# A change to a kernel

A Trainium2 kernel in Tile for eight cores. Each change is traced through the code before it is run; then its result is given, and at the end why.

## The inputs

From the reference program:

~~~python
kernel_name = 'mk_adj_preln_d2_adj_r2_8d61be'
~~~

The reference program's inputs, by name, type and shape, before any split over the cores:

~~~text
x: bfloat16 [4096, 128]
adj: bfloat16 [4096, 4096]
L0_gnn_W: bfloat16 [128, 128]
L0_gnn_attn_src: bfloat16 [1, 128]
L0_gnn_attn_dst: bfloat16 [1, 128]
L1_gnn_gat_W: bfloat16 [3, 128, 128]
L1_gnn_gat_a: bfloat16 [3, 256, 1]
L1_gnn_edge_Wih: bfloat16 [384, 128]
L1_gnn_edge_Whh: bfloat16 [384, 128]
L1_gnn_edge_bih: bfloat16 [384]
L1_gnn_edge_bhh: bfloat16 [384]
L1_gnn_node_Wih: bfloat16 [384, 128]
L1_gnn_node_Whh: bfloat16 [384, 128]
L1_gnn_node_bih: bfloat16 [384]
L1_gnn_node_bhh: bfloat16 [384]
~~~

## The kernel

This version passes the check below.

~~~python
import math
from contextlib import ExitStack
import concourse.bass as bass
from concourse import mybir
F32 = mybir.dt.float32
BF = mybir.dt.bfloat16
I32 = mybir.dt.int32
I16 = mybir.dt.int16
A = mybir.ActivationFunctionType
O = mybir.AluOpType
AX = mybir.AxisListType
NT = 32
GROUPS = [list(range(8))]
ROWS = ("core_a", "core_b", "hbm")
KAPPA = 1.9921875
MAGIC = 12582912.0
LOG2E = 1.4426950408889634
def input_shard_spec():
    return {"x": (ROWS, None), "adj": (ROWS, None)}
def kernel(tc, ins, outs):
    nc = tc.nc
    out = outs[0]
    with tc.sbuf_pool(name="const", bufs=1) as cp, tc.sbuf_pool(name="work", bufs=2) as wp, tc.psum_pool(
        name="psa", bufs=1
    ) as pa_:
        def sb(shape, dt, name):
            return cp.tile(shape, dt, name=name)
        W1 = 132
        W2 = 130
        rall = sb([128, 8, 4], BF, "rall")
        all1 = sb([128, 8, 4 * W1], BF, "all1")
        call = sb([128, 8, 24], BF, "call")
        all2 = sb([128, 8, 4 * W2], BF, "all2")
        all3 = sb([128, 8, 12], F32, "all3")
        allo = [sb([128, 8, 256], BF, f"allo{h}") for h in range(2)]
        dsts = [rall[:], all1[:], call[:], all2[:], all3[:], allo[0][:], allo[1][:]]
        with tc.collective(replica_groups=GROUPS, shared_outs=dsts, sems=len(dsts)) as cc:
            body(tc, nc, ins, out, sb, wp, pa_, cc, W1, W2, rall, all1, call, all2, all3, allo)
def body(tc, nc, ins, out, sb, wp, pa_, cc, W1, W2, rall, all1, call, all2, all3, allo):
    qn = [0]
    sems = list(cc.sems)
    def ps(shape, dt=F32):
        qn[0] = (qn[0] + 1) % 4
        return pp.tile(shape, dt, name="q", tag=f"q{qn[0]}", bufs=1)
    stage = ExitStack()
    pp = stage.enter_context(tc.psum_pool(name="psq", bufs=1))
    def psacc(shape=(128, 512), dt=F32):
        return [pa_.tile(list(shape), dt, name="acc", tag=f"a{b}", bufs=1) for b in range(4)]
    def allgather(dst, src):
        recv = sems.pop(0)
        inc = cc.remote_dma_broadcast_einops(dst, src, remote_sem=recv, repeat="R p f -> S p R f")
        cc.wait_inc(recv, inc, acquire=[dst])
    xs = sb([128, 4, 128], BF, "xs")
    nc.sync.dma_start(out=xs[:], in_=ins["x"].rearrange("(p b) f -> p b f", b=4))
    w0 = sb([128, 128], BF, "w0")
    asd = sb([128, 2], BF, "asd")
    nc.scalar.dma_start(out=asd[:, 0:1], in_=ins["L0_gnn_attn_src"].rearrange("a o -> o a"))
    nc.scalar.dma_start(out=asd[:, 1:2], in_=ins["L0_gnn_attn_dst"].rearrange("a o -> o a"))
    nc.sync.dma_start(out=w0[:], in_=ins["L0_gnn_W"][:, :])
    adjv = ins["adj"].rearrange("(p b) j -> p b j", b=4)
    V = [sb([128, 4, 1024], BF, f"V{c}") for c in range(4)]
    for c in range(2):
        nc.sync.dma_start(out=V[c][:], in_=adjv[:, :, c * 1024 : (c + 1) * 1024])
    warm = sb([1, 1], F32, "warm")
    nc.vector.memset(warm[:], 0.0)
    nc.scalar.activation(warm[:], warm[:], A.Exp)
    idf = sb([128, 128], F32, "idf")
    nc.gpsimd.memset(idf[:], 1.0)
    nc.gpsimd.affine_select(idf[:], idf[:], [[-1, 128]], O.is_equal, 0.0, base=0, channel_multiplier=1)
    idb = sb([128, 128], BF, "idb")
    nc.vector.tensor_copy(idb[:], idf[:])
    ones_b = sb([128, 128], BF, "ones_b")
    nc.vector.memset(ones_b[:], 1.0)
    mhalf = sb([128, 4], F32, "mhalf")
    nc.vector.memset(mhalf[:], -0.5)
    mine1 = sb([128, 4, W1], BF, "mine1")
    nc.gpsimd.memset(mine1[:, :, 128:W1], 0.0)
    mine3 = sb([128, 4, W2], BF, "mine3")
    nc.gpsimd.memset(mine3[:, :, 128:W2], 1.0)
    def bcast(ap, n):
        return ap.unsqueeze(2).to_broadcast([128, ap.shape[1], n])
    def ln_mean_var(src, nm):
        st = sb([128, 4, 6], F32, "st" + nm)
        mv = sb([128, 4, 2], F32, "mv" + nm)
        for b in range(4):
            nc.vector.bn_stats(st[:, b, :], src[:, b, :])
            nc.vector.bn_aggr(mv[:, b, :], st[:, b, :])
        return mv
    def ln_rstd(mv, nm):
        rstd = sb([128, 4], F32, "rstd" + nm)
        nc.gpsimd.tensor_scalar(rstd[:], mv[:, :, 1], 1e-5, None, O.add)
        nc.gpsimd.tensor_tensor(rstd[:], rstd[:], mhalf[:], O.pow)
        return rstd
    mv = ln_mean_var(xs, "0")
    xn = sb([128, 4, 128], BF, "xn")
    for b in range(4):
        nc.vector.tensor_scalar(xn[:, b, :], xs[:, b, :], mv[:, b, 0:1], 0.0, O.subtract, O.max)
    rstd = ln_rstd(mv, "0")
    pt = ps([128, 512], BF)
    for b in range(4):
        nc.tensor.transpose(pt[:, b * 128 : (b + 1) * 128], xn[:, b, :], idb[:])
    hT = sb([128, 512], BF, "hT")
    nc.vector.tensor_copy(hT[:], pt[:])
    pw = ps([128, 128], BF)
    nc.tensor.transpose(pw[:], w0[:], idb[:])
    w0T = sb([128, 128], BF, "w0T")
    nc.scalar.copy(w0T[:], pw[:])
    pu = ps([128, 2])
    nc.tensor.matmul(pu[:], lhsT=w0[:], rhs=asd[:], start=True, stop=True)
    ub = sb([128, 2], BF, "ub")
    nc.scalar.copy(ub[:], pu[:])
    pa = ps([128, 4, 2])
    for b in range(4):
        nc.tensor.matmul(pa[:, b, :], lhsT=hT[:, b * 128 : (b + 1) * 128], rhs=ub[:], start=True, stop=True)
    phw = ps([128, 4, 128])
    for b in range(4):
        nc.tensor.matmul(phw[:, b, :], lhsT=hT[:, b * 128 : (b + 1) * 128], rhs=w0T[:], start=True, stop=True)
    a = sb([128, 4, 2], F32, "a")
    nc.vector.tensor_tensor(a[:], pa[:], bcast(rstd[:], 2), O.mult)
    nc.vector.tensor_scalar(a[:], a[:], -40.0, 40.0, O.max, O.min)
    mine0 = sb([128, 4], BF, "mine0")
    nc.scalar.activation(mine0[:], a[:, :, 0], A.Exp, scale=-0.8)
    allgather(rall[:], mine0[:])
    rinv = rall[:].rearrange("p r b -> p (r b)")
    e1 = sb([128, 4], F32, "e1")
    nc.scalar.activation(e1[:], a[:, :, 0], A.Exp)
    e1r = sb([128, 4], F32, "e1r")
    nc.vector.tensor_tensor(e1r[:], e1[:], rstd[:], O.mult)
    nc.vector.tensor_tensor(mine1[:, 0:2, 0:128], phw[:, 0:2, :], bcast(e1r[:, 0:2], 128), O.mult)
    for b in range(2, 4):
        nc.scalar.activation(mine1[:, b, 0:128], phw[:, b, :], A.Copy, scale=e1r[:, b : b + 1])
    nc.scalar.copy(mine1[:, :, 128], e1[:])
    allgather(all1[:], mine1[:].rearrange("p b f -> p (b f)"))
    ext1 = all1[:].rearrange("p r (b f) -> p (r b) f", b=4)
    gcol = sb([128, 4], F32, "gcol")
    nc.scalar.activation(gcol[:], a[:, :, 1], A.Exp, scale=0.8)
    grep = sb([128, 4, 128], BF, "grep")
    nc.vector.tensor_copy(grep[:], bcast(gcol[:], 128))
    pg = ps([128, 512])
    for b in range(4):
        nc.tensor.matmul(pg[:, b * 128 : (b + 1) * 128], lhsT=grep[:, b, :], rhs=idb[:], start=True, stop=True)
    G = sb([128, 512], BF, "G")
    nc.vector.tensor_copy(G[:], pg[:])
    eps = sb([128, 4], F32, "eps")
    nc.scalar.activation(eps[:], a[:, :, 1], A.Exp, scale=-0.2)
    nc.gpsimd.tensor_scalar(eps[:], eps[:], 1e-8 * KAPPA, None, O.mult)
    xm1 = sb([128, 4, 128], F32, "xm1")
    nc.scalar.activation(xm1[:], xs[:], A.Copy, bias=-1.0)
    for c in range(2, 4):
        nc.gpsimd.tensor_copy(V[c][0:1, 0, 0:1], mine1[0:1, 3, 0:1])
        nc.sync.dma_start(out=V[c][:], in_=adjv[:, :, c * 1024 : (c + 1) * 1024])
    wts = sb([128, 5, 3, 128], BF, "wts")
    nc.gpsimd.tensor_copy(wts[0:1, :, 0, 0], mine1[0:1, 3, 0:5])
    gw = wts[:, 4, :, :]
    nc.sync.dma_start(out=gw, in_=ins["L1_gnn_gat_W"].rearrange("k f o -> f k o"))
    ga = sb([128, 3], BF, "ga")
    nc.sync.dma_start(out=ga[:], in_=ins["L1_gnn_gat_a"][:, 0:128, :].rearrange("k o one -> o (k one)"))
    wnat = {}
    for i, nm in enumerate(("node_Wih", "edge_Wih", "edge_Whh", "node_Whh")):
        wnat[nm] = wts[:, i, :, :]
        nc.sync.dma_start(out=wnat[nm], in_=ins["L1_gnn_" + nm].rearrange("(g p) f -> p g f", p=128))
    brow = {}
    for g in ("edge", "node"):
        brow[g] = sb([2, 512], BF, "brow_" + g)
        nc.gpsimd.memset(brow[g][:], 0.0)
        bi = ins[f"L1_gnn_{g}_bih"][:].unsqueeze(0)
        bh = ins[f"L1_gnn_{g}_bhh"][:].unsqueeze(0)
        nc.sync.dma_start(out=brow[g][0:1, 0:384], in_=bi)
        nc.sync.dma_start(out=brow[g][1:2, 0:256], in_=bh[:, 0:256])
        nc.sync.dma_start(out=brow[g][1:2, 384:512], in_=bh[:, 256:384])
    PT = sb([128, NT, 512], BF, "PT")
    Vt = [V[c][:].rearrange("p i (r q b) -> p i r b q", q=128, b=4) for c in range(4)]
    acc = psacc()
    for t0 in range(0, NT, 2):
        ptr = ps([128, 2, 512], BF)
        for tt in range(2):
            r, bb = divmod(t0 + tt, 4)
            for b in range(4):
                nc.tensor.transpose(ptr[:, tt, b * 128 : (b + 1) * 128], Vt[r // 2][:, b, r % 2, bb, :], idb[:])
        nc.scalar.activation(PT[:, t0 : t0 + 2, :], ptr[:], A.Copy, scale=KAPPA)
        mx = wp.tile([128, 2, 512], BF, name="mx", tag="mx", bufs=10)
        for tt in range(2):
            nc.vector.tensor_scalar(mx[:, tt, :], G[:], rinv[:, t0 + tt : t0 + tt + 1], None, O.max)
        if t0 % 8 == 2:
            for tt in range(2):
                nc.gpsimd.tensor_tensor(mx[:, tt, :], mx[:, tt, :], PT[:, t0 + tt, :], O.mult)
        else:
            nc.vector.tensor_tensor(mx[:], mx[:], PT[:, t0 : t0 + 2, :], O.mult)
        for tt in range(2):
            t = t0 + tt
            for b in range(4):
                nc.tensor.matmul(
                    acc[b][:, 0:129],
                    lhsT=mx[:, tt, b * 128 : (b + 1) * 128],
                    rhs=ext1[:, t, 0:129],
                    start=(t == 0),
                    stop=(t == NT - 1),
                )
    x1 = sb([128, 4, 128], F32, "x1")
    rd = sb([128, 4], F32, "rd")
    nrd = sb([128, 4], F32, "nrd")
    em = sb([128, 4, 128], F32, "em")
    o0 = sb([128, 4, 128], F32, "o0")
    for b in range(4):
        nc.vector.tensor_scalar(rd[:, b : b + 1], acc[b][:, 128:129], eps[:, b : b + 1], None, O.add)
    nc.vector.reciprocal(rd[:], rd[:])
    nc.vector.tensor_scalar(nrd[:], rd[:], -1.0, None, O.mult)
    st1 = sb([128, 4, 6], F32, "st1")
    mv1 = sb([128, 4, 2], F32, "mv1")
    h1 = sb([128, 4, 128], F32, "h1")
    h1Tf = sb([128, 512], F32, "h1Tf")
    pt32 = [ps([128, 256]) for _ in range(2)]
    for b in range(4):
        nc.scalar.activation(em[:, b, :], acc[b][:, 0:128], A.Relu, scale=nrd[:, b : b + 1])
        nc.scalar.activation(em[:, b, :], em[:, b, :], A.Exp, scale=-1.0)
        nc.gpsimd.tensor_tensor(em[:, b, :], em[:, b, :], xm1[:, b, :], O.add)
        nc.vector.tensor_scalar(o0[:, b, :], acc[b][:, 0:128], rd[:, b : b + 1], 0.0, O.mult, O.max)
        nc.vector.tensor_tensor(x1[:, b, :], o0[:, b, :], em[:, b, :], O.add)
        nc.vector.bn_stats(st1[:, b, :], x1[:, b, :])
        nc.vector.bn_aggr(mv1[:, b, :], st1[:, b, :])
        nc.vector.tensor_scalar(h1[:, b, :], x1[:, b, :], mv1[:, b, 0:1], 0.0, O.subtract, O.max)
        nc.tensor.transpose(pt32[b // 2][:, (b % 2) * 128 : (b % 2 + 1) * 128], h1[:, b, :], idf[:])
        if b % 2:
            nc.scalar.copy(h1Tf[:, (b - 1) * 128 : (b + 1) * 128], pt32[b // 2][:])
    rstd1 = ln_rstd(mv1, "1")
    rstdk = sb([128, 4], F32, "rstdk")
    nc.vector.tensor_scalar(rstdk[:], rstd1[:], 1.0 / KAPPA, None, O.mult)
    gwT = sb([128, 3, 128], BF, "gwT")
    pt = ps([128, 3, 128], BF)
    for k in range(3):
        nc.tensor.transpose(pt[:, k, :], gw[:, k, :], idb[:])
    nc.scalar.copy(gwT[:], pt[:])
    pv = ps([128, 3])
    for k in range(3):
        nc.tensor.matmul(pv[:, k : k + 1], lhsT=gwT[:, k, :], rhs=ga[:, k : k + 1], start=True, stop=True)
    v = sb([128, 3], F32, "v")
    nc.scalar.copy(v[:], pv[:])
    pc = ps([128, 4, 3])
    for b in range(4):
        nc.tensor.matmul(pc[:, b, :], lhsT=h1Tf[:, b * 128 : (b + 1) * 128], rhs=v[:], start=True, stop=True)
    cf = sb([128, 4, 3], F32, "cf")
    mine2 = sb([128, 4, 2, 3], BF, "mine2")
    nc.vector.tensor_tensor(cf[:], pc[:], bcast(rstdk[:], 3), O.mult)
    nc.vector.tensor_copy(mine2[:, :, 0, :], cf[:])
    nc.vector.tensor_tensor(mine2[:, :, 1, :], cf[:], mine2[:, :, 0, :], O.subtract)
    allgather(call[:], mine2[:].rearrange("p b c k -> p (b c k)"))
    c6 = call[:].rearrange("p r (b c) -> p (r b) c", b=4)
    for b in range(4):
        nc.scalar.activation(mine3[:, b, 0:128], h1[:, b, :], A.Copy, scale=rstd1[:, b : b + 1])
    allgather(all2[:], mine3[:].rearrange("p b f -> p (b f)"))
    ext2 = all2[:].rearrange("p r (b f) -> p (r b) f", b=4)
    pgw = psacc([128, 1024], BF)
    wT = {}
    for i, nm in enumerate(wnat):
        for k in range(3):
            nc.tensor.transpose(pgw[i][:, k * 128 : (k + 1) * 128], wnat[nm][:, k, :], idb[:])
        wT[nm] = sb([128, 384], BF, "T_" + nm)
        nc.scalar.copy(wT[nm][:], pgw[i][:, 0:384])
    U = sb([128, 3, 384], BF, "U")
    pgw = psacc()
    for k in range(3):
        nc.tensor.matmul(pgw[k][:, 0:384], lhsT=gwT[:, k, :], rhs=wT["node_Wih"][:], start=True, stop=True)
        nc.scalar.copy(U[:, k, :], pgw[k][:, 0:384])
    h1T = sb([128, 512], BF, "h1T")
    pth = pgw[3][:].bitcast(BF)
    for b in range(4):
        nc.tensor.transpose(pth[:, b * 128 : (b + 1) * 128], mine3[:, b, 0:128], idb[:])
    nc.scalar.copy(h1T[:], pth[:, 0:512])
    pid = nc.vector.partition_id()
    nid = sb([128, 128], BF, "nid")
    nc.vector.tensor_scalar(nid[:], idb[:], -1.0, 1.0, O.mult, O.add)
    dn = sb([128, 4], F32, "dn")
    djunk = sb([128, 128], BF, "djunk")
    for b in range(4):
        own = PT[:, bass.ds(pid * 4 + b, 1), b * 128 : (b + 1) * 128]
        nc.vector.scalar_tensor_tensor(
            djunk[:].unsqueeze(1), own, 1.0 / KAPPA, idb[:].unsqueeze(1), O.mult, O.mult, accum_out=dn[:, b : b + 1]
        )
        nc.vector.tensor_tensor(own, own, nid[:].unsqueeze(1), O.mult)
    id4 = idf[:].rearrange("p (g r) -> p g r", g=4)
    selz = sb([128, 3], F32, "selz")
    nc.vector.tensor_reduce(selz[:], id4[:, :, 0:6].rearrange("p g (c k) -> p k g c", k=3), AX.XY, O.add)
    selt = sb([128, 3], F32, "selt")
    nc.vector.tensor_reduce(selt[:], id4[:, :, 0:3].rearrange("p g k -> p k g"), AX.X, O.add)
    selb = sb([128, 3, 128], BF, "selb")
    nc.vector.tensor_copy(selb[:], bcast(selt[:], 128))
    zp = ps([128, 512])
    nc.vector.memset(zp[:], 0.0)
    for t in range(NT):
        g = t % 4
        nc.tensor.matmul(
            zp[32 * g : 32 * g + 6, :],
            lhsT=c6[:, t, :],
            rhs=PT[:, t, :],
            start=(t < 4),
            stop=(t >= NT - 4),
            tile_position=(0, 32 * g),
        )
    zs = sb([128, 512], F32, "zs")
    nc.vector.tensor_copy(zs[:], zp[:])
    pz = ps([128, 4, 3])
    for b in range(4):
        nc.tensor.matmul(pz[:, b, :], lhsT=zs[:, b * 128 : (b + 1) * 128], rhs=selz[:], start=True, stop=True)
    mine4 = sb([128, 12], F32, "mine4")
    nc.vector.tensor_copy(mine4[:], pz[:].rearrange("p b k -> p (b k)"))
    allgather(all3[:], mine4[:])
    zall = all3[:].rearrange("p r c -> p (r c)")
    tau = 32.0
    zc = sb([128, 96], F32, "zc")
    nc.vector.tensor_scalar(zc[:], zall, -1400.0, 1400.0, O.max, O.min)
    tz = sb([128, NT, 3], BF, "tz")
    nc.scalar.activation(tz[:].rearrange("p t k -> p (t k)"), zc[:], A.Exp, scale=1.0 / tau)
    tp_ = ps([128, 512])
    nc.vector.memset(tp_[:], 0.0)
    for t in range(NT):
        g = t % 4
        nc.tensor.matmul(
            tp_[32 * g : 32 * g + 3, :],
            lhsT=tz[:, t, :],
            rhs=PT[:, t, :],
            start=(t < 4),
            stop=(t >= NT - 4),
            tile_position=(0, 32 * g),
        )
    y = sb([128, 96], F32, "y")
    nc.vector.scalar_tensor_tensor(y[:], zc[:], 0.2, zc[:], O.mult, O.max)
    nc.vector.tensor_scalar(y[:], y[:], LOG2E, None, O.mult)
    ey = sb([128, 96], F32, "ey")
    nc.vector.tensor_scalar(ey[:], y[:], -0.5, None, O.add)
    nc.vector.tensor_scalar(ey[:], ey[:], MAGIC, None, O.add)
    nc.vector.tensor_scalar(ey[:], ey[:], MAGIC, None, O.subtract)
    nc.vector.tensor_tensor(y[:], y[:], ey[:], O.subtract)
    nc.scalar.activation(y[:], y[:], A.Exp, scale=math.log(2.0))
    nc.vector.tensor_scalar(ey[:], ey[:], 128.0, 126.0 * 128.0, O.mult, O.add)
    eb = sb([128, 96], F32, "eb")
    nc.vector.scalar_tensor_tensor(eb[:], y[:], 128.0, ey[:], O.mult, O.add)
    ts = sb([128, 512], BF, "ts")
    nc.vector.tensor_copy(ts[:], tp_[:])
    ns = sb([128, 3, 512], BF, "ns")
    ca = tau / 8.0 / 2**23
    cb = tau / 8.0 * (0.0862 - 127.0 - math.log2(KAPPA)) + 1.0
    pbs = []
    for k in range(3):
        pb = ps([128, 512])
        nc.tensor.matmul(pb[:], lhsT=selb[:, k, :], rhs=ts[:], start=True, stop=True)
        pbs.append(pb)
    for k in range(3):
        r1 = wp.tile([128, 512], I16, name="r1", tag="r1", bufs=3)
        nc.vector.tensor_scalar(r1[:], pbs[k][:].bitcast(I32), ca, cb, O.mult, O.add)
        r2 = wp.tile([128, 512], I16, name="r2", tag="r2", bufs=3)
        nc.vector.tensor_scalar(r2[:], r1[:], 0.2, 1.0, O.mult, O.add)
        nc.vector.tensor_tensor(r1[:], r1[:], r2[:], O.max)
        nc.vector.tensor_scalar(ns[:, k, :], r1[:], -1024.0, None, O.mult)
    stage.close()
    stage = ExitStack()
    pg_ = stage.enter_context(tc.psum_pool(name="psg", bufs=1))
    def gates():
        return [pg_.tile([128, 2, 512], F32, name="g", tag=f"g{h}", bufs=1) for h in range(2)]
    acc = psacc()
    def attention(t):
        w = wp.tile([128, 3, 512], BF, name="w", tag="w", bufs=8)
        wi = w[:].bitcast(I16)
        on_act = (2,) if t % 2 == 0 else (1, 2)
        for k in (2, 0, 1):
            col = eb[:, t * 3 + k : t * 3 + k + 1]
            if k in on_act:
                nc.scalar.activation(wi[:, k, :], ns[:, k, :], A.Relu, bias=col)
            else:
                nc.vector.tensor_scalar(wi[:, k, :], ns[:, k, :], col, 0.0, O.add, O.max)
        m = PT[:, t, :].bitcast(I16)
        nc.gpsimd.tensor_tensor(wi[:, 2, :], wi[:, 2, :], m, O.bitwise_and)
        if t % 4 == 3:
            nc.gpsimd.tensor_tensor(wi[:, 1, :], wi[:, 1, :], m, O.bitwise_and)
            nc.vector.tensor_tensor(wi[:, 0, :], wi[:, 0, :], m, O.bitwise_and)
        else:
            nc.vector.tensor_tensor(
                wi[:, 0:2, :], wi[:, 0:2, :], m.unsqueeze(1).to_broadcast([128, 2, 512]), O.bitwise_and
            )
        for k in range(3):
            for b in range(4):
                nc.tensor.matmul(
                    acc[b][:, k * 129 : (k + 1) * 129],
                    lhsT=w[:, k, b * 128 : (b + 1) * 128],
                    rhs=ext2[:, t, 0:129],
                    start=(t == 0 and k == 0),
                    stop=(t == NT - 1),
                    skip_group_check=True,
                )
    pn = gates()[0]
    for t in range(NT):
        nc.tensor.matmul(
            pn[:, 0, :], lhsT=ext2[:, t, 0:128], rhs=PT[:, t, :], start=(t == 0), stop=(t == NT - 1)
        )
        if t % 4 == 3:
            attention(t // 4)
    nsT = sb([128, 512], BF, "nsT")
    nc.scalar.activation(nsT[:], pn[:, 0, :], A.Copy, scale=1.0 / KAPPA)
    def gru_h(g, b, pg):
        whh = wT[g + "_Whh"]
        bl = slice(b * 128, (b + 1) * 128)
        nc.tensor.matmul(pg, lhsT=ones_b[0:2, :], rhs=brow[g][:], start=True, stop=False, skip_group_check=True)
        nc.tensor.matmul(
            pg[:, 0:256], lhsT=h1T[:, bl], rhs=whh[:, 0:256], start=False, stop=False, skip_group_check=True
        )
        nc.tensor.matmul(
            pg[:, 384:512], lhsT=h1T[:, bl], rhs=whh[:, 256:384], start=False, stop=True, skip_group_check=True
        )
    def gru_act(pg, nm):
        rz = wp.tile([128, 2, 256], BF, name="rz", tag="rz" + nm)
        nc.scalar.activation(rz[:], pg[:, :, 0:256], A.Tanh, scale=0.5)
        t1 = wp.tile([128, 2, 128], F32, name="t1", tag="t1")
        nc.vector.scalar_tensor_tensor(t1[:], rz[:, :, 0:128], 1.0, pg[:, :, 384:512], O.add, O.mult)
        nc.vector.scalar_tensor_tensor(t1[:], t1[:], 0.5, pg[:, :, 256:384], O.mult, O.add)
        n = wp.tile([128, 2, 128], BF, name="n", tag="n" + nm)
        nc.scalar.activation(n[:], t1[:], A.Tanh)
        return rz, n
    hn = mine3[:, :, 0:128]
    q = sb([128, 4, 128], F32, "q")
    ge = gates()
    for h in range(2):
        hs = slice(2 * h, 2 * h + 2)
        for b in (2 * h, 2 * h + 1):
            pg = ge[h][:, b % 2, :]
            gru_h("edge", b, pg)
            nc.tensor.matmul(
                pg[:, 0:384],
                lhsT=nsT[:, b * 128 : (b + 1) * 128],
                rhs=wT["edge_Wih"][:],
                start=False,
                stop=True,
                skip_group_check=True,
            )
        rz, n = gru_act(ge[h], "e")
        t2 = wp.tile([128, 2, 128], BF, name="t2", tag="t2")
        nc.vector.tensor_tensor(t2[:], hn[:, hs, :], n[:], O.subtract)
        zz = wp.tile([128, 2, 128], BF, name="zz", tag="zz")
        nc.vector.tensor_scalar(zz[:], rz[:, :, 128:256], 0.5, 0.5, O.mult, O.add)
        nc.vector.tensor_tensor(t2[:], t2[:], zz[:], O.mult)
        nc.vector.tensor_tensor(t2[:], t2[:], n[:], O.add)
        for b in (2 * h, 2 * h + 1):
            nc.vector.scalar_tensor_tensor(q[:, b, :], t2[:, b % 2, :], dn[:, b : b + 1], x1[:, b, :], O.mult, O.add)
        for t in range(8 + 4 * h, 12 + 4 * h):
            attention(t)
    hd = sb([128, 4, 128], BF, "hd")
    dh = sb([128, 4], F32, "dh")
    nc.vector.tensor_scalar(dh[:], dn[:], 0.5, None, O.mult)
    for b in range(4):
        nc.vector.tensor_scalar(hd[:, b, :], hn[:, b, :], dh[:, b : b + 1], None, O.mult)
    for t in range(16, 28):
        attention(t)
    gn = gates()
    for b in range(4):
        gru_h("node", b, gn[b // 2][:, b % 2, :])
    for t in range(28, 32):
        attention(t)
    D = sb([128, 4, 3], F32, "D")
    Y = sb([128, 4, 3, 128], BF, "Y")
    YT = sb([128, 4, 384], BF, "YT")
    acc3 = [acc[b][:, 0:387].rearrange("p (k f) -> p k f", k=3) for b in range(4)]
    for b in range(4):
        nc.vector.tensor_scalar(D[:, b, :], acc3[b][:, :, 128], 1e-30, 3.0, O.max, O.mult)
    nc.vector.reciprocal(D[:], D[:])
    for b in range(4):
        if b % 2:
            for k in range(3):
                nc.scalar.activation(Y[:, b, k, :], acc3[b][:, k, 0:128], A.Copy, scale=D[:, b, k : k + 1])
        else:
            nc.vector.tensor_tensor(Y[:, b, :, :], acc3[b][:, :, 0:128], bcast(D[:, b, :], 128), O.mult)
    pty = psacc([128, 1024], BF)
    for b in range(4):
        for k in range(3):
            nc.tensor.transpose(pty[b][:, k * 128 : (k + 1) * 128], Y[:, b, k, :], idb[:])
        if b % 2:
            nc.scalar.copy(YT[:, b, :], pty[b][:, 0:384])
        else:
            nc.vector.tensor_copy(YT[:, b, :], pty[b][:, 0:384])
    fin = sb([128, 4, 128], BF, "fin")
    outv = out.rearrange("(r p b) f -> p r b f", p=128, b=4)
    for b in range(4):
        pg = gn[b // 2][:, b % 2, :]
        for k in range(3):
            nc.tensor.matmul(
                pg[:, 0:384],
                lhsT=YT[:, b, k * 128 : (k + 1) * 128],
                rhs=U[:, k, :],
                start=False,
                stop=(k == 2),
                skip_group_check=True,
            )
    for h in range(2):
        hs = slice(2 * h, 2 * h + 2)
        rz, n = gru_act(gn[h], "n")
        base = wp.tile([128, 2, 128], F32, name="base", tag="base")
        nc.vector.scalar_tensor_tensor(base[:], rz[:, :, 128:256], 1.0, hd[:, hs, :], O.add, O.mult)
        nc.gpsimd.tensor_tensor(base[:], base[:], q[:, hs, :], O.add)
        cz = wp.tile([128, 2, 128], BF, name="cz", tag="cz")
        nc.vector.tensor_scalar(cz[:], rz[:, :, 128:256], -1.0, 1.0, O.mult, O.add)
        nc.vector.tensor_tensor(cz[:], cz[:], bcast(dh[:, hs], 128), O.mult)
        nc.vector.tensor_tensor(n[:], n[:], cz[:], O.mult)
        nc.vector.tensor_tensor(fin[:, hs, :], n[:], base[:], O.add)
        allgather(allo[h][:], fin[:, hs, :].rearrange("p b f -> p (b f)"))
        (nc.sync, nc.scalar)[h].dma_start(
            out=outv[:, :, hs, :], in_=allo[h][:].rearrange("p r (b f) -> p r b f", b=2)
        )
    stage.close()
~~~

## The check

Each version is built for the chip and then run in the instruction-level simulator with its race detector on. The run must end, and the outputs must be finite and agree with the reference within bounds. A version can fail by a data race, a semaphore race, a deadlock, NaN or inf, wrong values, a read of memory that it has not written, or a refusal by the build. The simulator fills memory that was never written with NaN and refuses most reads of bytes that still belong to an earlier tile. Tile gives a tile its slot at its first write; tiles of one tag take their slots in the order in which the code first writes them, while other ready work may be reordered; a deadlock over slots is found when the kernel is built.

## Change 1, to the kernel above

~~~diff
--- before.py
+++ after.py
@@ -46,10 +46,12 @@
     pp = stage.enter_context(tc.psum_pool(name="psq", bufs=1))
     def psacc(shape=(128, 512), dt=F32):
         return [pa_.tile(list(shape), dt, name="acc", tag=f"a{b}", bufs=1) for b in range(4)]
-    def allgather(dst, src):
+    def send(dst, src):
         recv = sems.pop(0)
         inc = cc.remote_dma_broadcast_einops(dst, src, remote_sem=recv, repeat="R p f -> S p R f")
-        cc.wait_inc(recv, inc, acquire=[dst])
+        return lambda: cc.wait_inc(recv, inc, acquire=[dst])
+    def allgather(dst, src):
+        send(dst, src)()
     xs = sb([128, 4, 128], BF, "xs")
     nc.sync.dma_start(out=xs[:], in_=ins["x"].rearrange("(p b) f -> p b f", b=4))
     w0 = sb([128, 128], BF, "w0")
@@ -168,34 +170,97 @@
         nc.sync.dma_start(out=brow[g][0:1, 0:384], in_=bi)
         nc.sync.dma_start(out=brow[g][1:2, 0:256], in_=bh[:, 0:256])
         nc.sync.dma_start(out=brow[g][1:2, 384:512], in_=bh[:, 256:384])
+    nid = sb([128, 128], BF, "nid")
+    nc.vector.tensor_scalar(nid[:], idb[:], -1.0, 1.0, O.mult, O.add)
+    id4 = idf[:].rearrange("p (g r) -> p g r", g=4)
+    selz = sb([128, 3], F32, "selz")
+    nc.vector.tensor_reduce(selz[:], id4[:, :, 0:6].rearrange("p g (c k) -> p k g c", k=3), AX.XY, O.add)
+    selt = sb([128, 3], F32, "selt")
+    nc.vector.tensor_reduce(selt[:], id4[:, :, 0:3].rearrange("p g k -> p k g"), AX.X, O.add)
+    selb = sb([128, 3, 128], BF, "selb")
+    nc.vector.tensor_copy(selb[:], bcast(selt[:], 128))
+    pid = nc.vector.partition_id()
+    ET = mybir.EngineType
+    order = ExitStack()
+    order.enter_context(tc.manual_schedule(engines={ET.PE, ET.Activation, ET.DVE, ET.Pool}))
     PT = sb([128, NT, 512], BF, "PT")
     Vt = [V[c][:].rearrange("p i (r q b) -> p i r b q", q=128, b=4) for c in range(4)]
     acc = psacc()
-    for t0 in range(0, NT, 2):
+    def turn(p):
         ptr = ps([128, 2, 512], BF)
         for tt in range(2):
-            r, bb = divmod(t0 + tt, 4)
+            r, bb = divmod(2 * p + tt, 4)
             for b in range(4):
-                nc.tensor.transpose(ptr[:, tt, b * 128 : (b + 1) * 128], Vt[r // 2][:, b, r % 2, bb, :], idb[:])
-        nc.scalar.activation(PT[:, t0 : t0 + 2, :], ptr[:], A.Copy, scale=KAPPA)
-        mx = wp.tile([128, 2, 512], BF, name="mx", tag="mx", bufs=10)
+                nc.tensor.transpose(
+                    ptr[:, tt, b * 128 : (b + 1) * 128], Vt[r // 2][:, b, r % 2, bb, :], idb[:]
+                )
+        nc.scalar.activation(PT[:, 2 * p : 2 * p + 2, :], ptr[:], A.Copy, scale=KAPPA)
+    mxs = []
+    def weigh(p):
+        mx = wp.tile([128, 2, 512], BF, name="mx", tag="mx", bufs=14)
+        t0 = 2 * p
         for tt in range(2):
             nc.vector.tensor_scalar(mx[:, tt, :], G[:], rinv[:, t0 + tt : t0 + tt + 1], None, O.max)
-        if t0 % 8 == 2:
+        if p % 4 == 1:
             for tt in range(2):
                 nc.gpsimd.tensor_tensor(mx[:, tt, :], mx[:, tt, :], PT[:, t0 + tt, :], O.mult)
         else:
             nc.vector.tensor_tensor(mx[:], mx[:], PT[:, t0 : t0 + 2, :], O.mult)
+        mxs.append(mx)
+    def gather(p):
         for tt in range(2):
-            t = t0 + tt
+            t = 2 * p + tt
             for b in range(4):
                 nc.tensor.matmul(
                     acc[b][:, 0:129],
-                    lhsT=mx[:, tt, b * 128 : (b + 1) * 128],
+                    lhsT=mxs[p][:, tt, b * 128 : (b + 1) * 128],
                     rhs=ext1[:, t, 0:129],
                     start=(t == 0),
                     stop=(t == NT - 1),
                 )
+    gwT = sb([128, 3, 128], BF, "gwT")
+    v = sb([128, 3], F32, "v")
+    U = sb([128, 3, 384], BF, "U")
+    wT = {}
+    def prep_gw():
+        pt = ps([128, 3, 128], BF)
+        for k in range(3):
+            nc.tensor.transpose(pt[:, k, :], gw[:, k, :], idb[:])
+        nc.scalar.copy(gwT[:], pt[:])
+    def prep_v():
+        pv = ps([128, 3])
+        for k in range(3):
+            nc.tensor.matmul(pv[:, k : k + 1], lhsT=gwT[:, k, :], rhs=ga[:, k : k + 1], start=True, stop=True)
+        nc.scalar.copy(v[:], pv[:])
+    def prep_w(nm):
+        pt = ps([128, 384], BF)
+        for k in range(3):
+            nc.tensor.transpose(pt[:, k * 128 : (k + 1) * 128], wnat[nm][:, k, :], idb[:])
+        wT[nm] = sb([128, 384], BF, "T_" + nm)
+        nc.scalar.copy(wT[nm][:], pt[:])
+    def prep_u(k):
+        pU = ps([128, 384])
+        nc.tensor.matmul(pU[:], lhsT=gwT[:, k, :], rhs=wT["node_Wih"][:], start=True, stop=True)
+        nc.scalar.copy(U[:, k, :], pU[:])
+    for p in range(8):
+        turn(p)
+        weigh(p)
+    for p in range(16):
+        if p >= 8:
+            weigh(p)
+        gather(p)
+        if 4 <= p < 12:
+            turn(p + 4)
+        if p == 12:
+            prep_gw()
+        elif p == 13:
+            prep_w("node_Wih")
+            prep_v()
+        elif p == 14:
+            prep_w("edge_Wih")
+            prep_w("edge_Whh")
+    prep_w("node_Whh")
+    prep_u(0)
     x1 = sb([128, 4, 128], F32, "x1")
     rd = sb([128, 4], F32, "rd")
     nrd = sb([128, 4], F32, "nrd")
@@ -209,83 +274,58 @@
     mv1 = sb([128, 4, 2], F32, "mv1")
     h1 = sb([128, 4, 128], F32, "h1")
     h1Tf = sb([128, 512], F32, "h1Tf")
-    pt32 = [ps([128, 256]) for _ in range(2)]
     for b in range(4):
         nc.scalar.activation(em[:, b, :], acc[b][:, 0:128], A.Relu, scale=nrd[:, b : b + 1])
         nc.scalar.activation(em[:, b, :], em[:, b, :], A.Exp, scale=-1.0)
         nc.gpsimd.tensor_tensor(em[:, b, :], em[:, b, :], xm1[:, b, :], O.add)
         nc.vector.tensor_scalar(o0[:, b, :], acc[b][:, 0:128], rd[:, b : b + 1], 0.0, O.mult, O.max)
+    for b in range(4):
         nc.vector.tensor_tensor(x1[:, b, :], o0[:, b, :], em[:, b, :], O.add)
         nc.vector.bn_stats(st1[:, b, :], x1[:, b, :])
         nc.vector.bn_aggr(mv1[:, b, :], st1[:, b, :])
         nc.vector.tensor_scalar(h1[:, b, :], x1[:, b, :], mv1[:, b, 0:1], 0.0, O.subtract, O.max)
-        nc.tensor.transpose(pt32[b // 2][:, (b % 2) * 128 : (b % 2 + 1) * 128], h1[:, b, :], idf[:])
-        if b % 2:
-            nc.scalar.copy(h1Tf[:, (b - 1) * 128 : (b + 1) * 128], pt32[b // 2][:])
     rstd1 = ln_rstd(mv1, "1")
     rstdk = sb([128, 4], F32, "rstdk")
+    pts = [ps([128, 256]) for _ in range(2)]
+    for b in range(4):
+        nc.tensor.transpose(pts[b // 2][:, (b % 2) * 128 : (b % 2 + 1) * 128], h1[:, b, :], idf[:])
+        if b % 2:
+            nc.scalar.copy(h1Tf[:, (b - 1) * 128 : (b + 1) * 128], pts[b // 2][:])
+    pc = ps([128, 4, 3])
+    for b in range(4):
+        nc.tensor.matmul(pc[:, b, :], lhsT=h1Tf[:, b * 128 : (b + 1) * 128], rhs=v[:], start=True, stop=True)
+    dn = sb([128, 4], F32, "dn")
+    dh = sb([128, 4], F32, "dh")
+    djunk = sb([128, 128], BF, "djunk")
+    for b in range(4):
+        own = PT[:, bass.ds(pid * 4 + b, 1), b * 128 : (b + 1) * 128]
+        nc.vector.scalar_tensor_tensor(
+            djunk[:].unsqueeze(1), own, 1.0 / KAPPA, idb[:].unsqueeze(1), O.mult, O.mult, accum_out=dn[:, b : b + 1]
+        )
+        nc.vector.tensor_tensor(own, own, nid[:].unsqueeze(1), O.mult)
+    zp = ps([128, 512])
+    nc.vector.memset(zp[:], 0.0)
     nc.vector.tensor_scalar(rstdk[:], rstd1[:], 1.0 / KAPPA, None, O.mult)
-    gwT = sb([128, 3, 128], BF, "gwT")
-    pt = ps([128, 3, 128], BF)
-    for k in range(3):
-        nc.tensor.transpose(pt[:, k, :], gw[:, k, :], idb[:])
-    nc.scalar.copy(gwT[:], pt[:])
-    pv = ps([128, 3])
-    for k in range(3):
-        nc.tensor.matmul(pv[:, k : k + 1], lhsT=gwT[:, k, :], rhs=ga[:, k : k + 1], start=True, stop=True)
-    v = sb([128, 3], F32, "v")
-    nc.scalar.copy(v[:], pv[:])
-    pc = ps([128, 4, 3])
-    for b in range(4):
-        nc.tensor.matmul(pc[:, b, :], lhsT=h1Tf[:, b * 128 : (b + 1) * 128], rhs=v[:], start=True, stop=True)
     cf = sb([128, 4, 3], F32, "cf")
     mine2 = sb([128, 4, 2, 3], BF, "mine2")
     nc.vector.tensor_tensor(cf[:], pc[:], bcast(rstdk[:], 3), O.mult)
     nc.vector.tensor_copy(mine2[:, :, 0, :], cf[:])
     nc.vector.tensor_tensor(mine2[:, :, 1, :], cf[:], mine2[:, :, 0, :], O.subtract)
-    allgather(call[:], mine2[:].rearrange("p b c k -> p (b c k)"))
+    recv_c = send(call[:], mine2[:].rearrange("p b c k -> p (b c k)"))
     c6 = call[:].rearrange("p r (b c) -> p (r b) c", b=4)
     for b in range(4):
         nc.scalar.activation(mine3[:, b, 0:128], h1[:, b, :], A.Copy, scale=rstd1[:, b : b + 1])
-    allgather(all2[:], mine3[:].rearrange("p b f -> p (b f)"))
+    recv_h = send(all2[:], mine3[:].rearrange("p b f -> p (b f)"))
     ext2 = all2[:].rearrange("p r (b f) -> p (r b) f", b=4)
-    pgw = psacc([128, 1024], BF)
-    wT = {}
-    for i, nm in enumerate(wnat):
-        for k in range(3):
-            nc.tensor.transpose(pgw[i][:, k * 128 : (k + 1) * 128], wnat[nm][:, k, :], idb[:])
-        wT[nm] = sb([128, 384], BF, "T_" + nm)
-        nc.scalar.copy(wT[nm][:], pgw[i][:, 0:384])
-    U = sb([128, 3, 384], BF, "U")
-    pgw = psacc()
-    for k in range(3):
-        nc.tensor.matmul(pgw[k][:, 0:384], lhsT=gwT[:, k, :], rhs=wT["node_Wih"][:], start=True, stop=True)
-        nc.scalar.copy(U[:, k, :], pgw[k][:, 0:384])
+    recv_c()
+    prep_u(1)
+    prep_u(2)
     h1T = sb([128, 512], BF, "h1T")
-    pth = pgw[3][:].bitcast(BF)
-    for b in range(4):
-        nc.tensor.transpose(pth[:, b * 128 : (b + 1) * 128], mine3[:, b, 0:128], idb[:])
-    nc.scalar.copy(h1T[:], pth[:, 0:512])
-    pid = nc.vector.partition_id()
-    nid = sb([128, 128], BF, "nid")
-    nc.vector.tensor_scalar(nid[:], idb[:], -1.0, 1.0, O.mult, O.add)
-    dn = sb([128, 4], F32, "dn")
-    djunk = sb([128, 128], BF, "djunk")
-    for b in range(4):
-        own = PT[:, bass.ds(pid * 4 + b, 1), b * 128 : (b + 1) * 128]
-        nc.vector.scalar_tensor_tensor(
-            djunk[:].unsqueeze(1), own, 1.0 / KAPPA, idb[:].unsqueeze(1), O.mult, O.mult, accum_out=dn[:, b : b + 1]
-        )
-        nc.vector.tensor_tensor(own, own, nid[:].unsqueeze(1), O.mult)
-    id4 = idf[:].rearrange("p (g r) -> p g r", g=4)
-    selz = sb([128, 3], F32, "selz")
-    nc.vector.tensor_reduce(selz[:], id4[:, :, 0:6].rearrange("p g (c k) -> p k g c", k=3), AX.XY, O.add)
-    selt = sb([128, 3], F32, "selt")
-    nc.vector.tensor_reduce(selt[:], id4[:, :, 0:3].rearrange("p g k -> p k g"), AX.X, O.add)
-    selb = sb([128, 3, 128], BF, "selb")
-    nc.vector.tensor_copy(selb[:], bcast(selt[:], 128))
-    zp = ps([128, 512])
-    nc.vector.memset(zp[:], 0.0)
+    pt = ps([128, 512], BF)
+    for b in range(4):
+        nc.tensor.transpose(pt[:, b * 128 : (b + 1) * 128], mine3[:, b, 0:128], idb[:])
+    nc.scalar.copy(h1T[:], pt[:])
+    nc.vector.tensor_scalar(dh[:], dn[:], 0.5, None, O.mult)
     for t in range(NT):
         g = t % 4
         nc.tensor.matmul(
@@ -303,15 +343,17 @@
         nc.tensor.matmul(pz[:, b, :], lhsT=zs[:, b * 128 : (b + 1) * 128], rhs=selz[:], start=True, stop=True)
     mine4 = sb([128, 12], F32, "mine4")
     nc.vector.tensor_copy(mine4[:], pz[:].rearrange("p b k -> p (b k)"))
-    allgather(all3[:], mine4[:])
+    recv_z = send(all3[:], mine4[:])
+    recv_h()
+    recv_z()
     zall = all3[:].rearrange("p r c -> p (r c)")
+    tp_ = ps([128, 512])
+    nc.vector.memset(tp_[:], 0.0)
     tau = 32.0
     zc = sb([128, 96], F32, "zc")
     nc.vector.tensor_scalar(zc[:], zall, -1400.0, 1400.0, O.max, O.min)
     tz = sb([128, NT, 3], BF, "tz")
     nc.scalar.activation(tz[:].rearrange("p t k -> p (t k)"), zc[:], A.Exp, scale=1.0 / tau)
-    tp_ = ps([128, 512])
-    nc.vector.memset(tp_[:], 0.0)
     for t in range(NT):
         g = t % 4
         nc.tensor.matmul(
@@ -339,14 +381,11 @@
     ns = sb([128, 3, 512], BF, "ns")
     ca = tau / 8.0 / 2**23
     cb = tau / 8.0 * (0.0862 - 127.0 - math.log2(KAPPA)) + 1.0
-    pbs = []
-    for k in range(3):
+    for k in (2, 0, 1):
         pb = ps([128, 512])
         nc.tensor.matmul(pb[:], lhsT=selb[:, k, :], rhs=ts[:], start=True, stop=True)
-        pbs.append(pb)
-    for k in range(3):
         r1 = wp.tile([128, 512], I16, name="r1", tag="r1", bufs=3)
-        nc.vector.tensor_scalar(r1[:], pbs[k][:].bitcast(I32), ca, cb, O.mult, O.add)
+        nc.scalar.activation(r1[:], pb[:].bitcast(I32), A.Copy, scale=ca, bias=cb)
         r2 = wp.tile([128, 512], I16, name="r2", tag="r2", bufs=3)
         nc.vector.tensor_scalar(r2[:], r1[:], 0.2, 1.0, O.mult, O.add)
         nc.vector.tensor_tensor(r1[:], r1[:], r2[:], O.max)
@@ -386,15 +425,6 @@
                     stop=(t == NT - 1),
                     skip_group_check=True,
                 )
-    pn = gates()[0]
-    for t in range(NT):
-        nc.tensor.matmul(
-            pn[:, 0, :], lhsT=ext2[:, t, 0:128], rhs=PT[:, t, :], start=(t == 0), stop=(t == NT - 1)
-        )
-        if t % 4 == 3:
-            attention(t // 4)
-    nsT = sb([128, 512], BF, "nsT")
-    nc.scalar.activation(nsT[:], pn[:, 0, :], A.Copy, scale=1.0 / KAPPA)
     def gru_h(g, b, pg):
         whh = wT[g + "_Whh"]
         bl = slice(b * 128, (b + 1) * 128)
@@ -405,22 +435,28 @@
         nc.tensor.matmul(
             pg[:, 384:512], lhsT=h1T[:, bl], rhs=whh[:, 256:384], start=False, stop=True, skip_group_check=True
         )
-    def gru_act(pg, nm):
-        rz = wp.tile([128, 2, 256], BF, name="rz", tag="rz" + nm)
+    def tanh_rz(pg, nm):
+        rz = wp.tile([128, 2, 256], BF, name="rz", tag="rz" + nm, bufs=2)
         nc.scalar.activation(rz[:], pg[:, :, 0:256], A.Tanh, scale=0.5)
+        return rz
+    def pre_n(pg, rz):
         t1 = wp.tile([128, 2, 128], F32, name="t1", tag="t1")
         nc.vector.scalar_tensor_tensor(t1[:], rz[:, :, 0:128], 1.0, pg[:, :, 384:512], O.add, O.mult)
         nc.vector.scalar_tensor_tensor(t1[:], t1[:], 0.5, pg[:, :, 256:384], O.mult, O.add)
-        n = wp.tile([128, 2, 128], BF, name="n", tag="n" + nm)
+        return t1
+    def tanh_n(t1, nm):
+        n = wp.tile([128, 2, 128], BF, name="n", tag="n" + nm, bufs=2)
         nc.scalar.activation(n[:], t1[:], A.Tanh)
-        return rz, n
+        return n
     hn = mine3[:, :, 0:128]
     q = sb([128, 4, 128], F32, "q")
-    ge = gates()
-    for h in range(2):
-        hs = slice(2 * h, 2 * h + 2)
+    hd = sb([128, 4, 128], BF, "hd")
+    nsT = sb([128, 512], BF, "nsT")
+    pn = gates()[0]
+    st = {}
+    def edge_mm(h):
         for b in (2 * h, 2 * h + 1):
-            pg = ge[h][:, b % 2, :]
+            pg = st["ge"][h][:, b % 2, :]
             gru_h("edge", b, pg)
             nc.tensor.matmul(
                 pg[:, 0:384],
@@ -430,7 +466,8 @@
                 stop=True,
                 skip_group_check=True,
             )
-        rz, n = gru_act(ge[h], "e")
+    def edge_mix(h, n, rz):
+        hs = slice(2 * h, 2 * h + 2)
         t2 = wp.tile([128, 2, 128], BF, name="t2", tag="t2")
         nc.vector.tensor_tensor(t2[:], hn[:, hs, :], n[:], O.subtract)
         zz = wp.tile([128, 2, 128], BF, name="zz", tag="zz")
@@ -439,20 +476,35 @@
         nc.vector.tensor_tensor(t2[:], t2[:], n[:], O.add)
         for b in (2 * h, 2 * h + 1):
             nc.vector.scalar_tensor_tensor(q[:, b, :], t2[:, b % 2, :], dn[:, b : b + 1], x1[:, b, :], O.mult, O.add)
-        for t in range(8 + 4 * h, 12 + 4 * h):
-            attention(t)
-    hd = sb([128, 4, 128], BF, "hd")
-    dh = sb([128, 4], F32, "dh")
-    nc.vector.tensor_scalar(dh[:], dn[:], 0.5, None, O.mult)
-    for b in range(4):
-        nc.vector.tensor_scalar(hd[:, b, :], hn[:, b, :], dh[:, b : b + 1], None, O.mult)
-    for t in range(16, 28):
+    for t in range(NT):
         attention(t)
-    gn = gates()
-    for b in range(4):
-        gru_h("node", b, gn[b // 2][:, b % 2, :])
-    for t in range(28, 32):
-        attention(t)
+        if t < 16:
+            for u in (2 * t, 2 * t + 1):
+                nc.tensor.matmul(
+                    pn[:, 0, :], lhsT=ext2[:, u, 0:128], rhs=PT[:, u, :], start=(u == 0), stop=(u == NT - 1)
+                )
+        if t < 4:
+            nc.vector.tensor_scalar(hd[:, t, :], hn[:, t, :], dh[:, t : t + 1], None, O.mult)
+        if t == 21:
+            nc.scalar.activation(nsT[:], pn[:, 0, :], A.Copy, scale=1.0 / KAPPA)
+            st["ge"] = gates()
+            edge_mm(0)
+            edge_mm(1)
+        if t == 26:
+            st["rz0"] = tanh_rz(st["ge"][0], "e")
+            st["rz1"] = tanh_rz(st["ge"][1], "e")
+        if t == 27:
+            st["t0"] = pre_n(st["ge"][0], st["rz0"])
+            st["t1"] = pre_n(st["ge"][1], st["rz1"])
+        if t == 28:
+            st["n0"] = tanh_n(st["t0"], "e")
+            st["n1"] = tanh_n(st["t1"], "e")
+        if t == 29:
+            edge_mix(0, st["n0"], st["rz0"])
+            edge_mix(1, st["n1"], st["rz1"])
+            gn = gates()
+            for b in range(4):
+                gru_h("node", b, gn[b // 2][:, b % 2, :])
     D = sb([128, 4, 3], F32, "D")
     Y = sb([128, 4, 3, 128], BF, "Y")
     YT = sb([128, 4, 384], BF, "YT")
@@ -467,15 +519,13 @@
         else:
             nc.vector.tensor_tensor(Y[:, b, :, :], acc3[b][:, :, 0:128], bcast(D[:, b, :], 128), O.mult)
     pty = psacc([128, 1024], BF)
-    for b in range(4):
+    for b in (0, 1, 2, 3):
         for k in range(3):
             nc.tensor.transpose(pty[b][:, k * 128 : (k + 1) * 128], Y[:, b, k, :], idb[:])
         if b % 2:
             nc.scalar.copy(YT[:, b, :], pty[b][:, 0:384])
         else:
             nc.vector.tensor_copy(YT[:, b, :], pty[b][:, 0:384])
-    fin = sb([128, 4, 128], BF, "fin")
-    outv = out.rearrange("(r p b) f -> p r b f", p=128, b=4)
     for b in range(4):
         pg = gn[b // 2][:, b % 2, :]
         for k in range(3):
@@ -487,19 +537,39 @@
                 stop=(k == 2),
                 skip_group_check=True,
             )
-    for h in range(2):
+    fin = sb([128, 4, 128], BF, "fin")
+    outv = out.rearrange("(r p b) f -> p r b f", p=128, b=4)
+    rz = [tanh_rz(gn[h], "n") for h in range(2)]
+    bases, czs, ns_ = [], [], []
+    def mix_a(h):
         hs = slice(2 * h, 2 * h + 2)
-        rz, n = gru_act(gn[h], "n")
+        t1 = pre_n(gn[h], rz[h])
+        ns_.append(tanh_n(t1, "n"))
         base = wp.tile([128, 2, 128], F32, name="base", tag="base")
-        nc.vector.scalar_tensor_tensor(base[:], rz[:, :, 128:256], 1.0, hd[:, hs, :], O.add, O.mult)
+        nc.vector.scalar_tensor_tensor(base[:], rz[h][:, :, 128:256], 1.0, hd[:, hs, :], O.add, O.mult)
         nc.gpsimd.tensor_tensor(base[:], base[:], q[:, hs, :], O.add)
         cz = wp.tile([128, 2, 128], BF, name="cz", tag="cz")
-        nc.vector.tensor_scalar(cz[:], rz[:, :, 128:256], -1.0, 1.0, O.mult, O.add)
+        nc.vector.tensor_scalar(cz[:], rz[h][:, :, 128:256], -1.0, 1.0, O.mult, O.add)
         nc.vector.tensor_tensor(cz[:], cz[:], bcast(dh[:, hs], 128), O.mult)
-        nc.vector.tensor_tensor(n[:], n[:], cz[:], O.mult)
-        nc.vector.tensor_tensor(fin[:, hs, :], n[:], base[:], O.add)
-        allgather(allo[h][:], fin[:, hs, :].rearrange("p b f -> p (b f)"))
+        bases.append(base)
+        czs.append(cz)
+    def mix_b(h):
+        hs = slice(2 * h, 2 * h + 2)
+        nc.vector.tensor_tensor(ns_[h][:], ns_[h][:], czs[h][:], O.mult)
+        nc.vector.tensor_tensor(fin[:, hs, :], ns_[h][:], bases[h][:], O.add)
+        return send(allo[h][:], fin[:, hs, :].rearrange("p b f -> p (b f)"))
+    def store(h):
+        hs = slice(2 * h, 2 * h + 2)
         (nc.sync, nc.scalar)[h].dma_start(
             out=outv[:, :, hs, :], in_=allo[h][:].rearrange("p r (b f) -> p r b f", b=2)
         )
+    mix_a(0)
+    recv0 = mix_b(0)
+    mix_a(1)
+    recv1 = mix_b(1)
+    recv0()
+    store(0)
+    recv1()
+    store(1)
+    order.close()
     stage.close()
~~~

### Trace

1. The hunks in order.
- `allgather` is split into `send`, which pops a semaphore and starts the broadcast, and a returned wait.
- `nid`, `selz`, `selt`, `selb` and `pid` move ahead of a new `tc.manual_schedule` over PE, Activation, DVE and Pool.
- The first pass becomes `turn`, `weigh` and `gather`. Tag `mx` goes from `bufs=10` to `bufs=14`, and the weight preparation moves from banks a0..a3 to q0..q3.
- `pts` replaces `pt32`. The own-block mask, `dn` and `zp` move up, and the waits for call, all2 and all3 are delayed.
- `r1` is now written by ScalarE, in the order k = 2, 0, 1.
- The `pn` sums, the edge gates and the node gates are spread over one 32-trip attention loop.
- The tail becomes `mix_a`, `mix_b` and `store`.

2. Semaphores. `sems.pop(0)` runs for rall, all1, call, all2, all3, allo[0], allo[1], the order of `dsts`. Each send pops its own, so no two transfers share a count. `recv_c()` follows two sends, `recv_h()` and `recv_z()` follow the third, and `recv0()` and `recv1()` follow both final sends. Every core sends before it waits, so no cross-core circle forms. Do any reads come before their wait? `c6` is first read in the zp loop, after `recv_c()`. `zall` is read after `recv_z()`. `ext2` is first read by attention(0), after `recv_h()`. The stores follow their receives. These are ordered.

3. First pass under program order. `for p in range(8)` does turn(p), weigh(p), so mx slots 0..7 are filled before any gather. Trip p=0 runs gather(0). Trip p=4 runs gather(4), turn(8). At p=8 weigh(8) reads PT rows 16 and 17, written by turn(8) four trips earlier. At p=14 weigh(14) takes the slot of mx 0, whose reader gather(0) is far earlier on PE. At p=15, weigh(15) reads what turn(15) wrote at p=11. turn(8) reads V[2], since r=4 and r//2=2, loaded by the earlier `nc.sync.dma_start`. Nothing waits on a later instruction.

4. Slots q. Six `ps` calls precede, the last one q2. Turns 0..15 use q3, q0, ... with the last one q2. prep_gw is q3, node_Wih q0, prep_v q1, edge_Wih q2, edge_Whh q3, node_Whh q0, prep_u(0) q1. Then pts are q2 and q3, pc q0, zp q1, prep_u(1) q2, prep_u(2) q3, the h1T `pt` q0, pz q1, tp_ q2, and the three pb q3, q0, q1. Could pz overwrite zp? `nc.vector.tensor_copy(zs[:], zp[:])` comes first and pz depends on zs. Could `pt` meet a live pc? `cf` has read pc earlier in program order. Each predecessor's last reader is printed before its successor's first write.

5. Weight preparation. `prep_w("node_Wih")` writes `wT["node_Wih"]` at p=13, and prep_u(0) reads it after the loop. `gwT` is written at p=12 before prep_v at p=13. All four wT names exist before `gru_h`. The BF transposes into BF tiles of 768 bytes stay in one bank.

6. The mask. `own` is read into `dn` and multiplied by `nid` after all sixteen weigh calls, and before the zp matmuls. The unmasked first pass has therefore consumed PT, and the z, t, `pn` and attention reads all see masked bytes. `dh` is computed from `dn` before `hd` uses it at t=0..3.

7. ScalarE writing r1. The input is a PSUM view as int32, 4-byte aligned, and the Trainium skill's page on PSUM allows ScalarE reads of any dtype. The output is int16 in SBUF, so the PSUM narrow-write hazard does not apply. Rounding may differ from VectorE, but `ns` is one offset per column and k. It multiplies both the numerator and column 128 of the same sum, so a step largely cancels in `D`.

8. Gates. `pn` holds tag g0. Trips t=0..15 add u=2t and 2t+1: t=0 starts at u=0, t=7 adds 14 and 15, t=15 stops at u=31. At t=21 `nsT` reads pn, then edge_mm(0) writes the new g0. tanh_rz at 26 and pre_n at 27 read both tiles, and gn is first written at t=29, later than those. Each b has its own 512-float bank, so `start=True` by `brow` clears only that bank. The U matmuls after the loop accumulate with `start=False` on set bits. w has 8 slots: attention(8) waits for PE's attention(0), which is earlier; attention(21) waits for attention(13). No circle.

9. The tail. Tags rzn, nn, t1, base and cz each hold at most two live tiles with two buffers. `mix_b(0)` reads ns_[0], czs[0], bases[0] after mix_a(0) made them. `fin` halves are disjoint, as are the two allo tiles.

10. Space. `mx` grows by 4 × 2048 = 8192 bytes a partition, so the total is needed, with small tiles rounded to 32 bytes.
- Collective destinations: 64+8448+384+8320+384+8192 = 25792.
- xs, w0, asd, V, warm, idf, idb, ones_b, mhalf, mine1, mine3 bring 63072.
- The prelude through xm1, then wts, ga and brow, brings 75776. PT brings 108544.
- x1, rd, nrd, em, o0, st1, mv1, h1, h1Tf, rstd1 and rstdk bring 119040.
- gwT, v, cf, mine2, four wT, U, h1T bring 126368. nid, dn, djunk, the sel tiles, zs, mine4 bring 129856.
- zc, tz, y, ey, eb, ts, ns, nsT bring 136704. q, hd, dh, D, Y, YT, fin bring 147040.
- Work pool: mx 28672, w 24576, r1 and r2 6144, rz 4096, t1 2048, n 2048, t2 and zz 2048, base 2048, cz 1024, together 72704.

The sum is 219744 bytes. Before the change it was 211552.

11. Which limit applies? The Trainium skill's page on SBUF gives 224 KiB active less 16 KiB of descriptor scratch, about 208 KiB, or 212992 bytes. The passing code lies 1440 under that, less than one further mx buffer. The new version lies 6752 over. Do any tiles share bytes to make up for it? The const tiles have distinct names at `bufs=1` in one pool that stays open, and both pools are open together. V is not reused, and the diff removes no SBUF tile. Without the scratch the limit would be 229376 and the total would fit. The printed lines do not show the scratch being given up.

12. Weighing. Orders, slots, semaphores and banks all close. The riskiest new access is the masking of `own`, closed by its place after the last weigh. What does not close is the allocation: `bufs=14` takes the sum past the stated usable size, and the build would meet that before anything runs. The forecast is a refusal for lack of SBUF, with real doubt about whether the scratch is reserved here.

Verdict before the run: the build refuses it (chance of passing: 38 in 100).

### Result

The version was refused by the build.

~~~text
ValueError: Not enough space for pool "work" with 71 kb per partition, max_allocated=0 in MemoryType.SB. There was 64.25 kb per partition left
Pool allocated at kernel.py:31
~~~

## Trying a fix

Step 10 found it: its 72704 bytes are the message's 71 kb for "work", against 64.25 kb, or 65792 bytes, left. Each `mx` buffer costs 2048: eleven need 66560, ten need 64512. `bufs=14` must return to 10, which keeps the eight early `weigh` calls.

~~~diff
--- before.py
+++ after.py
@@ -198,5 +198,5 @@
     mxs = []
     def weigh(p):
-        mx = wp.tile([128, 2, 512], BF, name="mx", tag="mx", bufs=14)
+        mx = wp.tile([128, 2, 512], BF, name="mx", tag="mx", bufs=10)
         t0 = 2 * p
         for tt in range(2):
~~~

The work pool becomes 64512 bytes, 1280 under what is left. With ten slots, weigh(10) waits for gather(0), and weigh(15) for gather(5); both gathers stand earlier on PE, so no circle forms. The refusal came before any run, so the fixed engine order, the moved waits and the ScalarE rounding of `r1` are still untested, and they carry most of the doubt. Chance of passing: 80 in 100.

The patched version was refused by the build.

~~~text
(TensorTensor: I-899)Source Kernel "test_kernel:timed_kernel"File "kernel.py",line 410 [ERROR] [NCC_EBIR039] Integer operation bitwise_and with dtype int16 not supported on Pool engine - This operation/dtype combination is not supported on Pool engine. Bitwise ops (and, or, xor, not) are only supported on DVE for 32-bit integers. abs_value_int is a unary op and not valid for TensorTensor.
~~~

### A second try, on top of the first

The first fault is gone: the allocation passed, and a refusal that it hid shows. Line 410, counted from the hunk headers, is `nc.gpsimd.tensor_tensor(wi[:, 2, :], wi[:, 2, :], m, O.bitwise_and)` in `attention`. The message refuses `bitwise_and` on int16 for Pool. The same line stands in the passing kernel, so its text is not new; the change newly puts these calls under `manual_schedule` with `ET.Pool`. That this sets off the refusal is only likely, as the message names no schedule. The repair gives the AND to an engine that takes it. VectorE already masks `wi[:, 0:2, :]` with int16 `bitwise_and`. Dropping `ET.Pool` from the schedule would rest on the guess. The `wi[:, 1, :]` AND for `t % 4 == 3` makes the same request of Pool and moves too.

~~~diff
--- before.py
+++ after.py
@@ -408,7 +408,7 @@
                 nc.vector.tensor_scalar(wi[:, k, :], ns[:, k, :], col, 0.0, O.add, O.max)
         m = PT[:, t, :].bitcast(I16)
-        nc.gpsimd.tensor_tensor(wi[:, 2, :], wi[:, 2, :], m, O.bitwise_and)
+        nc.vector.tensor_tensor(wi[:, 2, :], wi[:, 2, :], m, O.bitwise_and)
         if t % 4 == 3:
-            nc.gpsimd.tensor_tensor(wi[:, 1, :], wi[:, 1, :], m, O.bitwise_and)
+            nc.vector.tensor_tensor(wi[:, 1, :], wi[:, 1, :], m, O.bitwise_and)
             nc.vector.tensor_tensor(wi[:, 0, :], wi[:, 0, :], m, O.bitwise_and)
         else:
~~~

No `bitwise_and` is left on Pool, and the operands and the space total stay the same. In each `attention` call ScalarE writes its planes before VectorE masks them, and ScalarE needs nothing later from VectorE, so no circle forms. The doubt is whether VectorE's own int16 `bitwise_and` is accepted, since the message speaks of 32-bit integers, and whether the run, not yet reached, shows a race or wrong values. Chance of passing: 77 in 100.

The patched version passed the check.

The pass confirms that ten `mx` slots fit and that the build takes these int16 ANDs on VectorE; nothing ran on a chip. The patch cures both refusals for the check, but gives up the four added slots and Pool's share of the ANDs. "`bufs=14` must return to 10" is false: five `w` slots instead of eight would free 9216 bytes, more than the 6912 missing.

## Why change 1 failed

Two faults stood here, and the first hid the second. A pool must fit in what the pools opened before it leave per partition, as the message shows. Before the change ten `mx` slots left 1280 bytes spare, less than one more slot.

The second rule comes from the second message: an engine must support the operation for the operand's dtype, and Pool is refused `bitwise_and` on int16. That rule names no schedule and no slot count. The change did not write or edit these calls, and nothing printed shows what let the same calls through in the passing kernel, so what set off this refusal stays open. Moving both calls to VectorE removes the combination whichever way that is.

On a chip. The build refuses this version, so no program exists and nothing reaches a chip.

The trace in hindsight. The forecast of a refusal for lack of SBUF was right, and steps 10 and 11 decided it. Step 11 is slightly off twice. "1440 under that": the space left allows 1280. "6752 over": the shortage is 6912. The tiles printed in "const" recount to 147040, while the space left out of 208 KiB implies 147200; no printed line accounts for those 160 bytes.

Step 12's "real doubt about whether the scratch is reserved" is settled: the space left agrees with about 208 KiB, not 224 KiB. Its "What does not close is the allocation" names one fault where the tries met two; no step weighed the Pool ANDs, which the diff leaves as they were.

The first try's forecast left out that second refusal as well. The patched version then ran and passed, which bears out the order of semaphores, slots and banks, with ten `mx` slots and the ANDs on VectorE.

To carry over. When a change raises `bufs` in an SBUF pool of a nearly full kernel, total all pools in bytes against the roughly 208 KiB usable per partition, and compare the added slots with the spare space. Tiles whose uses do not overlap can share a tag, at the size of the largest. A refusal over space can hide a later one, so check engine, operation and dtype of each instruction too.
